# A change to a kernel

A Trainium2 kernel in Tile for eight cores. Each change is traced through the code before it is run; then its result is given, and at the end why.

## The inputs

From the reference program:

~~~python
kernel_name = 'mk_decoder_preln_d1_seqx_r4_d85932'
~~~

The reference program's inputs, by name, type and shape, before any split over the cores:

~~~text
x: bfloat16 [4, 512, 256]
ctx_1024: bfloat16 [4, 64, 256]
L0_attn_query_proj: bfloat16 [16, 16, 256]
L0_attn_key_proj: bfloat16 [16, 16, 256]
L0_attn_value_proj: bfloat16 [16, 64, 256]
L0_attn_output_proj: bfloat16 [256, 16, 64]
L0_xattn_fm_w: bfloat16 [16, 16]
L0_xattn_fm_b: bfloat16 [16]
L0_xattn_fc_w: bfloat16 [256, 512]
L0_xattn_fc_b: bfloat16 [256]
L0_ffn_W_r: bfloat16 [256, 256]
L0_ffn_W_k: bfloat16 [256, 256]
L0_ffn_W_v: bfloat16 [256, 256]
L0_ffn_mu_r: bfloat16 [256]
L0_ffn_mu_k: bfloat16 [256]
~~~

## The kernel

This version passes the check below.

~~~python
import ml_dtypes
import numpy as np
import concourse.bass as bass
from concourse import mybir
from concourse.libnrt import (
    PhysicalAddress,
    get_dma_mask_from_physical,
    logical_to_physical_core_id,
)
F = mybir.ActivationFunctionType
A = mybir.AluOpType
X = mybir.AxisListType.X
BF = mybir.dt.bfloat16
F32 = mybir.dt.float32
HF = mybir.dt.float16
POOL = mybir.EngineType.Pool
B_WO, B_FC, B_WV, B_RK, NB = 0, 8, 12, 14, 22
def input_shard_spec():
    ab = ("core_a", "core_b")
    every = ("core_a", "core_b", "hbm")
    return {
        "x": (ab, None, None),
        "ctx_1024": (ab, None, None),
        "L0_attn_query_proj": (None, "hbm", None),
        "L0_attn_key_proj": ("hbm", None, None),
        "L0_attn_value_proj": ("hbm", None, None),
        "L0_attn_output_proj": (every, None, None),
        "L0_xattn_fc_w": (every, None),
        "L0_ffn_W_r": (every, None),
        "L0_ffn_W_k": (every, None),
        "L0_ffn_W_v": (every, None),
    }
def _peer(arm, rank):
    lg = arm.logical - arm.logical % 8 + rank
    phys = logical_to_physical_core_id(lg % 128, arm.node_id_4, trn_type="TRN2")
    return PhysicalAddress.from_phys(phys), get_dma_mask_from_physical(arm.pa.phys, phys)
def _consts():
    c = np.zeros((128, 128 + 128 + 2 + 8), np.float32)
    i = np.arange(128)
    c[i, i] = 1.0
    c[:, 128:256] = i[:, None] // 16 == i[None, :] // 16
    par = (i // 16) % 2
    c[:, 256] = par == 0
    c[:, 257] = par == 1
    c[:, 258:266] = (i[:, None] // 16 == np.arange(8)[None, :]) / 16.0
    sel = np.zeros((16, 1024), np.float32)
    for h in range(16):
        sel[h, 64 * h : 64 * h + 64] = -1.0
    return c.astype(ml_dtypes.bfloat16), sel.astype(ml_dtypes.bfloat16), np.eye(128, dtype=np.float16)
def kernel(tc, ins, outs):
    nc = tc.nc
    out = outs[0]
    cst_np, sel_np, idh_np = _consts()
    cst_d = nc.inline_tensor(cst_np, name="cst_tab")
    sel_d = nc.inline_tensor(sel_np, name="sel_tab")
    idh_d = nc.inline_tensor(idh_np, name="idh_tab")
    ALL = [list(range(8))]
    with (
        tc.sbuf_pool(name="w", bufs=1) as wp,
        tc.sbuf_pool(name="wk", bufs=2) as kp,
        tc.psum_pool(name="px", bufs=1) as px,
        tc.manual_schedule(),
    ):
        def T(shape, dt, name):
            return wp.tile(shape, dt, name=name)
        xn = T([128, 4, 256], BF, "xn")
        cst = T([128, 266], BF, "cst")
        idh_t = T([128, 128], HF, "idh")
        sel = T([16, 1024], BF, "sel")
        wqk = T([128, 2, 256], BF, "wqk")
        wv = T([128, 4, 256], BF, "wv")
        wn = T([32, NB * 128], HF, "wn")
        wrk = T([32, 2, 256], HF, "wrk")
        mub = T([32, 2, 256], HF, "mub")
        fmw = T([16, 16], BF, "fmw")
        fmb_c = T([16, 1], BF, "fmb_c")
        fmb_r = T([1, 16], BF, "fmb_r")
        fcb = T([1, 256], BF, "fcb")
        ctx2 = T([128, 256], BF, "ctx2")
        xw = T([128, 2, 256], BF, "xw")
        g = T([128, 8, 2, 256], BF, "g")
        win = [T([128, 2, 256], HF, f"win{i}") for i in range(4)]
        all_w = T([128, 8, NB * 32], HF, "all_w")
        mine = T([128, NB * 32], HF, "mine")
        hrecv = T([128, 2], HF, "hrecv")
        hsend = T([128, 2], HF, "hsend")
        eps = T([128, 1], F32, "eps")
        ones = T([1, 128], BF, "ones")
        dum = T([128, 1], F32, "dum")
        zer = T([128, 512], BF, "zer")
        xr = ins["x"][0].rearrange("(t p) d -> p t d", p=128)
        nc.sync.dma_start(out=xn[:, 0:2, :], in_=xr[:, 0:2, :])
        nc.scalar.dma_start(out=xn[:, 2:4, :], in_=xr[:, 2:4, :])
        nc.sync.dma_start(out=wqk[:, 0, :], in_=ins["L0_attn_query_proj"].rearrange("k h d -> h k d"))
        nc.scalar.dma_start(out=wqk[:, 1, :], in_=ins["L0_attn_key_proj"].rearrange("h k d -> (h k) d"))
        nc.sync.dma_start(out=cst[:], in_=cst_d[:, :])
        nc.sync.dma_start(
            out=wv[:],
            in_=ins["L0_attn_value_proj"].rearrange("h v d -> (h v) d").rearrange("(t p) d -> p t d", p=128),
        )
        nc.sync.dma_start(out=idh_t[:], in_=idh_d[:, :])
        nc.gpsimd.dma_start(out=wn[:, 0:1024], in_=ins["L0_attn_output_proj"].rearrange("d h v -> d (h v)"))
        nc.gpsimd.dma_start(out=wn[:, 1024:1536], in_=ins["L0_xattn_fc_w"][:, :])
        nc.gpsimd.dma_start(out=wrk[:, 0, :], in_=ins["L0_ffn_W_r"][:, :])
        nc.gpsimd.dma_start(out=wrk[:, 1, :], in_=ins["L0_ffn_W_k"][:, :])
        nc.gpsimd.dma_start(
            out=mub[:, 0, :], in_=ins["L0_ffn_mu_r"].rearrange("(o p) -> o p", o=1).broadcast_to([32, 256])
        )
        nc.gpsimd.dma_start(
            out=mub[:, 1, :], in_=ins["L0_ffn_mu_k"].rearrange("(o p) -> o p", o=1).broadcast_to([32, 256])
        )
        nc.gpsimd.dma_start(out=wn[:, 1536:1792], in_=ins["L0_ffn_W_v"][:, :])
        nc.sync.dma_start(out=ctx2[0:64, :], in_=ins["ctx_1024"][0])
        nc.sync.dma_start(out=ctx2[64:128, :], in_=ins["ctx_1024"][0])
        nc.sync.dma_start(out=fmw[:], in_=ins["L0_xattn_fm_w"][:, :])
        nc.sync.dma_start(out=fmb_c[:], in_=ins["L0_xattn_fm_b"].rearrange("(p o) -> p o", o=1))
        nc.sync.dma_start(out=fmb_r[:], in_=ins["L0_xattn_fm_b"].rearrange("(o p) -> o p", o=1))
        nc.sync.dma_start(out=fcb[:], in_=ins["L0_xattn_fc_b"].rearrange("(o p) -> o p", o=1))
        nc.sync.dma_start(out=sel[:], in_=sel_d[:, :])
        pid = nc.sync.partition_id()
        half = pid & 1
        nc.sync.dma_start(out=xw[:], in_=ins["x"][0, bass.ds(half * 256, 256), :].rearrange("(t p) d -> p t d", p=128))
        ident = cst[:, 0:128]
        idh = idh_t[:]
        bmask = cst[:, 128:256]
        mk8 = cst[:, 258:266]
        nc.vector.memset(zer[:].bitcast(F32), 0.0)
        nc.vector.memset(eps[:], 1e-5)
        nc.scalar.activation(dum[:], eps[:], F.Abs_reciprocal_sqrt)
        nc.vector.memset(hrecv[:], 0.0)
        nc.vector.memset(ones[:], 1.0)
        nc.vector.memset(g[:].bitcast(F32), 0.0)
        VB = T([128, 8, 2, 33], BF, "VB")
        cc_cm = tc.collective(
            replica_groups=ALL,
            shared_outs=[g[:], hrecv[:], all_w[:]] + [w_[:] for w_ in win],
            sems=8,
        )
        cc = cc_cm.__enter__()
        ps_cm = tc.psum_pool(name="ps", bufs=1)
        pp = ps_cm.__enter__()
        def S(shape=(128, 2, 512), dt=F32, name="s"):
            return pp.tile(list(shape), dt, name=name, tag="s", bufs=3)
        def O(shape=(128, 512), dt=F32, name="o"):
            return pp.tile(list(shape), dt, name=name, tag="o", bufs=1)
        def PX(shape=(128, 512), dt=F32, name="o"):
            return px.tile(list(shape), dt, name=name, tag="x", bufs=1)
        wt = O(name="wt")
        for _ in range(9):
            nc.tensor.matmul(wt[:], zer[:, 0:128], zer[:])
        mv = T([128, 4, 2], F32, "mv")
        rs = T([128, 4], F32, "rs")
        xh = T([128, 4, 256], HF, "xh")
        bn = T([128, 4, 6], F32, "bn")
        wqkT = T([128, 2, 2, 128], HF, "wqkT")
        wvT = T([128, 2, 512], HF, "wvT")
        xT = T([128, 2, 512], HF, "xT")
        tpw = S((128, 2, 2, 128), BF, "tpw")
        for i in range(2):
            for b in range(2):
                nc.tensor.transpose(tpw[:, i, b, :], wqk[:, i, 128 * b : 128 * b + 128], ident)
        for t in range(4):
            nc.vector.bn_stats(bn[:, t, :], xn[:, t, :])
            nc.vector.bn_aggr(mv[:, t, :], bn[:, t, :])
            nc.scalar.activation(rs[:, t : t + 1], mv[:, t, 1:2], F.Abs_reciprocal_sqrt, bias=eps[:])
            if t == 1:
                nc.scalar.copy(wqkT[:], tpw[:])
        tpv = S((128, 2, 512), BF, "tpv")
        for b in range(2):
            for r in range(4):
                nc.tensor.transpose(tpv[:, b, 128 * r : 128 * r + 128], wv[:, r, 128 * b : 128 * b + 128], ident)
        tpx = S((128, 2, 512), HF, "tpx")
        for t in range(4):
            nc.vector.tensor_scalar(
                xh[:, t, :], xn[:, t, :], mv[:, t, 0:1], rs[:, t : t + 1], op0=A.subtract, op1=A.mult
            )
            for b in range(2):
                nc.tensor.transpose(tpx[:, b, 128 * t : 128 * t + 128], xh[:, t, 128 * b : 128 * b + 128], idh)
        nc.scalar.copy(wvT[:], tpv[:])
        nc.vector.tensor_copy(xT[:, 0, :], tpx[:, 0, :])
        nc.scalar.copy(xT[:, 1, :], tpx[:, 1, :])
        mpar = T([128, 2], F32, "mpar")
        nc.vector.tensor_copy(mpar[:], cst[:, 256:258])
        qT = T([128, 512], HF, "qT")
        kM = [T([128, 512], HF, f"kM{i}") for i in range(2)]
        qk = S(name="qk")
        for i in range(2):
            for b in range(2):
                nc.tensor.matmul(qk[:, i, :], wqkT[:, i, b, :], xT[:, b, :], start=b == 0, stop=b == 1)
        nc.scalar.mul(qT[:], qk[:, 0, :], 0.25)
        for c in range(2):
            sl = slice(256 * c, 256 * c + 256)
            nc.vector.tensor_scalar(kM[0][:, sl], qk[:, 1, sl], mpar[:, 0:1], None, op0=A.mult)
        nc.scalar.activation(kM[1][:], qk[:, 1, :], F.Copy, scale=mpar[:, 1:2])
        vN = T([128, 4, 8, 64], HF, "vN")
        def emit_v(t):
            vv = (O if t % 2 == 0 else PX)(name="vv")
            for b in range(2):
                nc.tensor.matmul(
                    vv[:], xT[:, b, 128 * t : 128 * t + 128], wvT[:, b, :], start=b == 0, stop=b == 1
                )
            dst = vN[:, t].rearrange("p h v -> p (h v)")
            if t < 2:
                nc.scalar.copy(dst, vv[:])
            else:
                nc.vector.tensor_copy(dst, vv[:])
        def wsl(blk):
            return all_w[:, :, 32 * blk : 32 * blk + 32]
        WK = T([128, 2, 2, 256], HF, "WK")
        def emit_w_fold():
            wab = wn[:, B_RK * 128 :].rearrange("p (a i c) -> p a i c", a=2, i=2)
            nc.gpsimd.tensor_tensor(wab[:, 0], wrk[:], mub[:], op=A.mult)
            nc.gpsimd.tensor_tensor(wab[:, 1], wrk[:], wab[:, 0], op=A.subtract)
        def emit_w_pack():
            tw = O((128, NB, 32), HF, "tw")
            for j in range(NB):
                nc.tensor.transpose(tw[:, j, :], wn[:, 128 * j : 128 * j + 128], idh[0:32, 0:32])
            nc.scalar.copy(mine[:], tw[:].rearrange("p a b -> p (a b)"))
            cc.remote_dma_broadcast_einops(all_w[:], mine[:], remote_sem=cc.sems[7], repeat="R p f -> S p R f")
        def emit_w_land():
            cc.wait_inc(cc.sems[7], 16, acquire=[all_w[:]])
            for ab in range(2):
                for c in range(2):
                    nc.gpsimd.tensor_copy(
                        WK[:, ab, c, :].rearrange("p (r j) -> p r j", r=8), wsl(B_RK + 4 * ab + 2 + c)
                    )
        BdT = T([128, 128], HF, "BdT")
        bcol = T([128, 2], F32, "bcol")
        KB = T([128, 2, 2, 8, 64], BF, "KB")
        ctxT = T([128, 2, 128], HF, "ctxT")
        KT = T([128, 2, 2, 64], BF, "KT")
        R16 = T([16, 8, 16], BF, "R16")
        FM = T([16, 8, 16], BF, "FM")
        br = T([1, 16, 16], BF, "br")
        def emit_ctx0():
            nc.gpsimd.memset(VB[:], 0.0)
            nc.gpsimd.memset(VB[0:64, :, 0, 32:33], 1.0)
            nc.gpsimd.memset(VB[64:128, :, 1, 32:33], 1.0)
            nc.gpsimd.tensor_copy(R16[:], ident[0:16, 0:16].unsqueeze(1).broadcast_to([16, 8, 16]))
            nc.gpsimd.tensor_copy(FM[:], fmw[:].unsqueeze(1).broadcast_to([16, 8, 16]))
            nc.gpsimd.tensor_copy(br[:], fmb_r[:].unsqueeze(1).broadcast_to([1, 16, 16]))
        def emit_ctx1():
            pc = PX((128, 256), F32, "pc")
            r16 = R16[:].rearrange("p a b -> p (a b)")
            nc.tensor.matmul(pc[:, 0:128], FM[:].rearrange("p a b -> p (a b)"), r16)
            nc.tensor.matmul(pc[:, 128:129], r16, fmb_c[:])
            nc.vector.tensor_tensor(BdT[:], pc[:, 0:128], bmask, op=A.mult)
            nc.vector.tensor_copy(bcol[:, 0:1], pc[:, 128:129])
            nc.vector.tensor_scalar(bcol[:, 1:2], pc[:, 128:129], -1.0, None, op0=A.mult)
            tw = O((128, 2, 128), BF, "tw")
            for b in range(2):
                nc.tensor.transpose(tw[:, b, :], ctx2[:, 128 * b : 128 * b + 128], ident)
            nc.vector.tensor_copy(ctxT[:], tw[:])
        def emit_ctx2():
            zc = PX((128, 512), F32, "zc")
            for b in range(2):
                nc.tensor.matmul(zc[:, 256 + 64 * b : 320 + 64 * b], BdT[:], ctxT[:, b, 0:64])
            for b in range(2):
                zb = zc[:, 128 * b : 128 * b + 128]
                nc.tensor.matmul(zb, ones[:], br[:].rearrange("p a b -> p (a b)")[:, 0:128], start=True, stop=False)
                nc.tensor.matmul(zb, ctxT[:, b, :], BdT[:], start=False, stop=True)
            zk = zc[:, 256:384].rearrange("p (b k) -> p b k", b=2)
            nc.scalar.activation(KT[:, 0], zk, F.Exp, bias=bcol[:, 0:1])
            nc.scalar.activation(KT[:, 1], zk, F.Exp, bias=bcol[:, 1:2], scale=-1.0)
            zv = zc[:, 0:256].rearrange("p (i h e) -> p i h e", i=8, h=2)
            for h in range(2):
                rows = slice(64 * h, 64 * h + 64)
                nc.scalar.activation(VB[rows, :, h, 0:16], zv[rows, :, h, :], F.Exp)
                nc.scalar.activation(VB[rows, :, h, 16:32], zv[rows, :, h, :], F.Exp, scale=-1.0)
        def emit_kb(s):
            for b in range(2):
                nc.gpsimd.tensor_tensor(
                    KB[:, s, b],
                    KT[:, s, b, :].unsqueeze(1).broadcast_to([128, 8, 64]),
                    mk8.unsqueeze(2).broadcast_to([128, 8, 64]),
                    op=A.mult,
                )
        sums = T([128, 8, 4], F32, "sums")
        rec = T([128, 8, 4], F32, "rec")
        nmx = T([128, 8, 4], F32, "nmx")
        vs = T([128, 8, 4, 64], HF, "vs")
        E = [kp.tile([128, 4, 512], HF, name=f"E{i}", tag=f"E{i}", bufs=1) for i in range(3)]
        sc = {}
        def emit_S(gi):
            h, m2 = gi // 2, gi % 2
            rows = slice(32 * (h // 2), 32 * (h // 2) + 32)
            sc[gi] = S(name="sc")
            for j in range(2):
                m = 2 * m2 + j
                nc.tensor.matmul(sc[gi][:, j, :], kM[h % 2][rows, 128 * m : 128 * m + 128], qT[rows, :])
        def emit_max(gi):
            h, m2 = gi // 2, gi % 2
            nc.vector.tensor_reduce(nmx[:, h, 2 * m2 : 2 * m2 + 2], sc[gi][:], op=A.max, axis=X, negate=True)
        def emit_exp(gi):
            h, m2 = gi // 2, gi % 2
            for j in range(2):
                m = 2 * m2 + j
                nc.scalar.activation(
                    E[h % 3][:, m, :], sc[gi][:, j, :], F.Exp, bias=nmx[:, h, m : m + 1],
                    accum_out=sums[:, h, m : m + 1],
                )
        def emit_vs(h, eng, ms=slice(0, 4)):
            n = ms.stop - ms.start
            nc.vector.reciprocal(rec[:, h, ms], sums[:, h, ms])
            eng.tensor_tensor(
                vs[:, h, ms], vN[:, ms, h, :], rec[:, h, ms].unsqueeze(2).broadcast_to([128, n, 64]), op=A.mult
            )
        po = [None]
        def emit_AV(h, ms=(0, 1, 2, 3)):
            hi = h % 2
            if hi == 0 and ms[0] == 0:
                po[0] = O(name="po")
            for m in ms:
                nc.tensor.matmul(
                    po[0][64 * hi : 64 * hi + 64, :], vs[:, h, m, :], E[h % 3][:, m, :], start=m == 0, stop=m == 3
                )
        def emit_send(i):
            oT = kp.tile([128, 512], HF, name="oT")
            if i < 3:
                nc.vector.tensor_copy(oT[:], po[0][:])
            else:
                nc.vector.tensor_copy(oT[:, 0:256], po[0][:, 0:256])
                nc.scalar.copy(oT[:, 256:512], po[0][:, 256:512])
            for arm in tc.SwitchCoreId([POOL]):
                me = arm.logical % 8
                q = me % 2
                pa, mask = _peer(arm, me ^ 1)
                assert mask == 0xFFFF
                cc.remote_dma_fused(
                    [
                        bass.RemoteDMATransfer(
                            dma_engine_mask=mk,
                            src=oT[:, 256 * hf : 256 * hf + 256],
                            dst=bass.Dst(win[i][:, q, :], rid=to.rid, pnc=to.pnc, write_sem=cc.sems[i].sem),
                        )
                        for mk, hf, to in ((0x00FF, 1 - q, pa), (0xFF00, q, arm.pa))
                    ]
                )
        def emit_recv(i):
            cc.wait_inc(cc.sems[i], 16, acquire=[win[i][:]])
        emit_w_fold()
        emit_ctx0()
        emit_S(0)
        emit_S(1)
        emit_max(0)
        emit_v(0)
        emit_v(1)
        emit_exp(0)
        emit_max(1)
        emit_S(2)
        emit_exp(1)
        emit_max(2)
        emit_v(2)
        emit_v(3)
        emit_w_pack()
        for gi in range(2, 16):
            h = gi // 2
            if gi + 1 < 16:
                emit_S(gi + 1)
            if gi == 15:
                emit_vs(7, nc.vector, slice(0, 2))
            if gi % 2 == 0:
                emit_vs(h - 1, nc.gpsimd if h != 7 else nc.vector)
            emit_exp(gi)
            if gi + 1 < 16:
                emit_max(gi + 1)
            if gi % 2 == 0:
                emit_AV(h - 1)
                if h % 2 == 0:
                    emit_send(h // 2 - 1)
            if gi == 15:
                emit_AV(7, (0, 1))
            if gi == 4:
                emit_ctx1()
            elif gi == 6:
                emit_w_land()
                emit_ctx2()
                emit_kb(0)
            elif gi == 8:
                emit_kb(1)
            if gi == 10:
                emit_recv(0)
            elif gi == 14:
                emit_recv(1)
        emit_vs(7, nc.vector, slice(2, 4))
        nc.scalar.activation(dum[:], sums[:, 7, 3:4], F.Abs_reciprocal_sqrt)
        emit_AV(7, (2, 3))
        emit_send(3)
        emit_recv(2)
        emit_recv(3)
        x1 = px.tile([128, 2, 256], F32, name="x1", tag="x", bufs=1)
        for t in range(2):
            nc.tensor.matmul(x1[:, t, :], ident, xw[:, t, :], start=t == 0, stop=False, skip_group_check=True)
        for i in range(4):
            for t in (1, 0):
                for q in range(2):
                    nc.tensor.matmul(
                        x1[:, t, :].rearrange("p (r j) -> p r j", r=8),
                        win[i][:, q, 128 * t : 128 * t + 128], wsl(B_WO + 4 * q + i),
                        start=False, stop=(i == 3 and q == 1), skip_group_check=True,
                    )
        ps_cm.__exit__(None, None, None)
        pq_cm = tc.psum_pool(name="pq", bufs=1)
        pq = pq_cm.__enter__()
        def S2(shape, dt, name):
            return pq.tile(list(shape), dt, name=name, tag="s2", bufs=2)
        def O2(shape, dt, name):
            return pq.tile(list(shape), dt, name=name, tag="o2", bufs=3)
        TT = (1, 0)
        def layernorm(dst):
            mv_ = kp.tile([128, 2, 2], F32, name="mvp")
            rs_ = kp.tile([128, 2], F32, name="rsp")
            bn_ = kp.tile([128, 2, 6], F32, name="bnp")
            for t in TT:
                nc.vector.bn_stats(bn_[:, t, :], x1[:, t, :])
                nc.vector.bn_aggr(mv_[:, t, :], bn_[:, t, :])
                nc.scalar.activation(rs_[:, t : t + 1], mv_[:, t, 1:2], F.Abs_reciprocal_sqrt, bias=eps[:])
            for t in TT:
                nc.vector.tensor_scalar(
                    dst[t][:], x1[:, t, :], mv_[:, t, 0:1], rs_[:, t : t + 1], op0=A.subtract, op1=A.mult
                )
            return rs_
        xq = [T([128, 256], HF, f"xq{t}") for t in range(2)]
        rs2 = layernorm(xq)
        nc.scalar.activation(dum[:], rs2[:, 0:1], F.Exp, scale=-1.0)
        Q, sn, st, mxT, ET, u = {}, {}, {}, {}, {}, {}
        qTt = {}
        for t in TT:
            tq = O2((128, 2, 128), HF, "tq")
            for b in range(2):
                nc.tensor.transpose(tq[:, b, :], xq[t][:, 128 * b : 128 * b + 128], idh)
            qTt[t] = kp.tile([128, 2, 128], HF, name="qTt")
            nc.vector.tensor_copy(qTt[t][:], tq[:])
        for t in TT:
            zq = O2((128, 2, 128), F32, "zq")
            nc.tensor.matmul(zq[:].rearrange("p a b -> p (a b)"), BdT[:], qTt[t][:].rearrange("p a b -> p (a b)"))
            Q[t] = kp.tile([128, 2, 2, 128], BF, name="Q")
            nc.scalar.activation(Q[t][:, 0], zq[:], F.Exp, bias=bcol[:, 0:1])
            nc.scalar.activation(Q[t][:, 1], zq[:], F.Exp, bias=bcol[:, 1:2], scale=-1.0)
            sn[t] = S2((128, 2, 512), F32, "sn")
            for b in range(2):
                for s in range(2):
                    nc.tensor.matmul(
                        sn[t][:, b, :], Q[t][:, s, b, :], KB[:, s, b].rearrange("p h k -> p (h k)"),
                        start=s == 0, stop=s == 1,
                    )
        mx = {}
        for t in TT:
            mx[t] = kp.tile([128, 16], BF, name="mx")
            nc.vector.tensor_reduce(mx[t][:], sn[t][:].rearrange("p b (h k) -> p (b h) k", k=64), op=A.max, axis=X)
            tm = O2((16, 128), BF, "tm")
            nc.tensor.transpose(tm[:], mx[t][:], ident)
            mxT[t] = kp.tile([16, 128], BF, name="mxT")
            nc.scalar.copy(mxT[t][:], tm[:])
            st[t] = S2((128, 8, 128), F32, "st")
            for i in range(8):
                b, c = i // 4, 128 * (i % 4)
                for s in range(2):
                    nc.tensor.matmul(
                        st[t][:, i, :], KB[:, s, b].rearrange("p h k -> p (h k)")[:, c : c + 128], Q[t][:, s, b, :],
                        start=s == 0, stop=False,
                    )
                nc.tensor.matmul(st[t][:, i, :], sel[:, 128 * i : 128 * i + 128], mxT[t][:], start=False, stop=True)
            ET[t] = kp.tile([128, 8, 128], BF, name="ET")
            nc.scalar.activation(ET[t][:], st[t][:], F.Exp)
        for t in TT:
            u = S2((128, 2, 512), F32, "u")
            for i in range(8):
                c = 66 * (i % 4)
                nc.tensor.matmul(
                    u[:, i // 4, c : c + 66], ET[t][:, i, :], VB[:, i].rearrange("p h f -> p (h f)"),
                    start=True, stop=True, skip_group_check=True,
                )
            ru = kp.tile([128, 2, 8], F32, name="ru")
            ob = kp.tile([128, 2, 8, 32], BF, name="ob")
            uv = u[:, :, 0:264].rearrange("p b (h f) -> p b h f", f=33)
            nc.vector.reciprocal(ru[:], uv[:, :, :, 32])
            for b in range(2):
                nc.vector.tensor_tensor(
                    ob[:, b], uv[:, b, :, 0:32], ru[:, b].unsqueeze(2).broadcast_to([128, 8, 32]), op=A.mult
                )
            to = O2((128, 4, 128), BF, "to")
            obf = ob[:].rearrange("p b h f -> p (b h f)")
            for c in range(4):
                nc.tensor.transpose(to[:, c, :], obf[:, 128 * c : 128 * c + 128], ident)
            oTt = kp.tile([128, 4, 128], BF, name="oTt")
            nc.vector.tensor_copy(oTt[:], to[:])
            nc.tensor.matmul(x1[:, t, :], ones[:], fcb[:], start=False, stop=False, skip_group_check=True)
            for c in range(4):
                nc.tensor.matmul(
                    x1[:, t, :].rearrange("p (r j) -> p r j", r=8), oTt[:, c, :], wsl(B_FC + c),
                    start=False, stop=c == 3, skip_group_check=True,
                )
        nc.scalar.activation(dum[:], ET[0][:, 0, 0:1], F.Abs_reciprocal_sqrt, bias=eps[:])
        rs3 = layernorm(xq)
        nc.scalar.activation(dum[:], rs3[:, 0:1], F.Tanh)
        xp = T([128, 2, 257], HF, "xp")
        for t in TT:
            tq = O2((128, 2, 128), HF, "tq")
            for b in range(2):
                nc.tensor.transpose(tq[:, b, :], xq[t][:, 128 * b : 128 * b + 128], idh)
            nc.vector.tensor_copy(xp[:, :, 1 + 128 * t : 129 + 128 * t], tq[:])
            if t == 1:
                nc.vector.tensor_copy(hsend[:], tq[:, :, 127])
                for arm in tc.SwitchCoreId([POOL]):
                    me = arm.logical % 8
                    if me % 2 == 0:
                        pa, mask = _peer(arm, me ^ 1)
                        cc.remote_dma(
                            hrecv[:], hsend[:], remote_sem=cc.sems[4], pid=pa.pnc, routing_id=pa.rid,
                            dma_engine_mask=mask,
                        )
                    else:
                        cc.wait_inc(cc.sems[4], 16, acquire=[hrecv[:]])
        nc.vector.tensor_copy(xp[:, :, 0], hrecv[:])
        y = T([128, 2, 256], BF, "y")
        kt = S2((128, 2, 2, 128), F32, "kt")
        rn = S2((128, 2, 256), F32, "rn")
        for t in TT:
            cur = slice(1 + 128 * t, 129 + 128 * t)
            prv = slice(128 * t, 128 + 128 * t)
            for d in range(2):
                n = 0
                for ab, sl in ((0, cur), (1, prv)):
                    for c in range(2):
                        nc.tensor.matmul(
                            kt[:, t, d, :], WK[:, ab, c, 128 * d : 128 * d + 128], xp[:, c, sl],
                            start=n == 0, stop=n == 3,
                        )
                        n += 1
            n = 0
            for ab, sl in ((0, cur), (1, prv)):
                for c in range(2):
                    nc.tensor.matmul(
                        rn[:, t, :].rearrange("p (r j) -> p r j", r=8), xp[:, c, sl], wsl(B_RK + 4 * ab + c),
                        start=n == 0, stop=n == 3,
                    )
                    n += 1
            kr = kp.tile([128, 2, 128], F32, name="kr")
            nc.scalar.activation(kr[:], kt[:, t], F.Relu, scale=0.5**0.5)
            ka = kp.tile([128, 2, 128], BF, name="ka")
            nc.scalar.activation(ka[:], kr[:], F.Square)
            th = kp.tile([128, 256], F32, name="th")
            nc.scalar.activation(th[:], rn[:, t, :], F.Tanh, scale=0.5)
            kv = O2((128, 256), F32, "kv")
            for d in range(2):
                nc.tensor.matmul(
                    kv[:].rearrange("p (r j) -> p r j", r=8), ka[:, d, :], wsl(B_WV + d), start=d == 0, stop=d == 1
                )
            tmp = kp.tile([128, 256], F32, name="tmp")
            nc.vector.scalar_tensor_tensor(tmp[:], th[:], 1.0, kv[:], op0=A.add, op1=A.mult)
            nc.vector.tensor_tensor(y[:, t, :], tmp[:], x1[:, t, :], op=A.add)
            for arm in tc.SwitchCoreId([POOL]):
                me = arm.logical % 8
                pa, mask = _peer(arm, 0)
                cc.remote_dma(
                    g[:, me, t, :], y[:, t, :], remote_sem=cc.sems[5 + t], pid=pa.pnc, routing_id=pa.rid,
                    dma_engine_mask=mask,
                )
        for t in TT:
            for arm in tc.SwitchCoreId([POOL]):
                me = arm.logical % 8
                if me == 0:
                    tot = 0
                    for r in range(8):
                        src, _ = _peer(arm, r)
                        tot += bin(get_dma_mask_from_physical(src.phys, arm.pa.phys)).count("1")
                    cc.wait_inc(cc.sems[5 + t], tot, acquire=[g[:, :, t, :]])
            nc.sync.dma_start(
                out=out.rearrange("b (h t p) d -> p (b h) t d", h=2, p=128)[:, :, t, :], in_=g[:, :, t, :]
            )
        pq_cm.__exit__(None, None, None)
        cc_cm.__exit__(None, None, None)
~~~

## The check

Each version is built for the chip and then run in the instruction-level simulator with its race detector on. The run must end, and the outputs must be finite and agree with the reference within bounds. A version can fail by a data race, a semaphore race, a deadlock, NaN or inf, wrong values, a read of memory that it has not written, or a refusal by the build. The simulator fills memory that was never written with NaN and refuses most reads of bytes that still belong to an earlier tile. Tile gives a tile its slot at its first write; tiles of one tag take their slots in the order in which the code first writes them, while other ready work may be reordered; a deadlock over slots is found when the kernel is built.

## Change 1, to the kernel above

~~~diff
--- before.py
+++ after.py
@@ -35,14 +35,15 @@
     phys = logical_to_physical_core_id(lg % 128, arm.node_id_4, trn_type="TRN2")
     return PhysicalAddress.from_phys(phys), get_dma_mask_from_physical(arm.pa.phys, phys)
 def _consts():
-    c = np.zeros((128, 128 + 128 + 2 + 8), np.float32)
+    c = np.zeros((128, 128 + 128 + 2 + 4 + 1), np.float32)
     i = np.arange(128)
     c[i, i] = 1.0
     c[:, 128:256] = i[:, None] // 16 == i[None, :] // 16
     par = (i // 16) % 2
     c[:, 256] = par == 0
     c[:, 257] = par == 1
-    c[:, 258:266] = (i[:, None] // 16 == np.arange(8)[None, :]) / 16.0
+    c[:, 258:262] = ((i[:, None] // 16) % 4 == np.arange(4)[None, :]) / 16.0
+    c[:, 262] = np.where(i < 64, 1.0, -1.0)
     sel = np.zeros((16, 1024), np.float32)
     for h in range(16):
         sel[h, 64 * h : 64 * h + 64] = -1.0
@@ -64,7 +65,7 @@
         def T(shape, dt, name):
             return wp.tile(shape, dt, name=name)
         xn = T([128, 4, 256], BF, "xn")
-        cst = T([128, 266], BF, "cst")
+        cst = T([128, 263], BF, "cst")
         idh_t = T([128, 128], HF, "idh")
         sel = T([16, 1024], BF, "sel")
         wqk = T([128, 2, 256], BF, "wqk")
@@ -91,14 +92,14 @@
         xr = ins["x"][0].rearrange("(t p) d -> p t d", p=128)
         nc.sync.dma_start(out=xn[:, 0:2, :], in_=xr[:, 0:2, :])
         nc.scalar.dma_start(out=xn[:, 2:4, :], in_=xr[:, 2:4, :])
+        nc.sync.dma_start(out=cst[:], in_=cst_d[:, :])
+        nc.scalar.dma_start(out=wqk[:, 1, :], in_=ins["L0_attn_key_proj"].rearrange("h k d -> (h k) d"))
         nc.sync.dma_start(out=wqk[:, 0, :], in_=ins["L0_attn_query_proj"].rearrange("k h d -> h k d"))
-        nc.scalar.dma_start(out=wqk[:, 1, :], in_=ins["L0_attn_key_proj"].rearrange("h k d -> (h k) d"))
-        nc.sync.dma_start(out=cst[:], in_=cst_d[:, :])
+        nc.sync.dma_start(out=idh_t[:], in_=idh_d[:, :])
         nc.sync.dma_start(
             out=wv[:],
             in_=ins["L0_attn_value_proj"].rearrange("h v d -> (h v) d").rearrange("(t p) d -> p t d", p=128),
         )
-        nc.sync.dma_start(out=idh_t[:], in_=idh_d[:, :])
         nc.gpsimd.dma_start(out=wn[:, 0:1024], in_=ins["L0_attn_output_proj"].rearrange("d h v -> d (h v)"))
         nc.gpsimd.dma_start(out=wn[:, 1024:1536], in_=ins["L0_xattn_fc_w"][:, :])
         nc.gpsimd.dma_start(out=wrk[:, 0, :], in_=ins["L0_ffn_W_r"][:, :])
@@ -123,13 +124,12 @@
         ident = cst[:, 0:128]
         idh = idh_t[:]
         bmask = cst[:, 128:256]
-        mk8 = cst[:, 258:266]
+        mk4 = cst[:, 258:262]
         nc.vector.memset(zer[:].bitcast(F32), 0.0)
         nc.vector.memset(eps[:], 1e-5)
         nc.scalar.activation(dum[:], eps[:], F.Abs_reciprocal_sqrt)
         nc.vector.memset(hrecv[:], 0.0)
         nc.vector.memset(ones[:], 1.0)
-        nc.vector.memset(g[:].bitcast(F32), 0.0)
         VB = T([128, 8, 2, 33], BF, "VB")
         cc_cm = tc.collective(
             replica_groups=ALL,
@@ -145,9 +145,11 @@
             return pp.tile(list(shape), dt, name=name, tag="o", bufs=1)
         def PX(shape=(128, 512), dt=F32, name="o"):
             return px.tile(list(shape), dt, name=name, tag="x", bufs=1)
-        wt = O(name="wt")
-        for _ in range(9):
-            nc.tensor.matmul(wt[:], zer[:, 0:128], zer[:])
+        wt = PX(name="wt")
+        def warm(n):
+            for _ in range(n):
+                nc.tensor.matmul(wt[:], zer[:, 0:128], zer[:])
+        warm(6)
         mv = T([128, 4, 2], F32, "mv")
         rs = T([128, 4], F32, "rs")
         xh = T([128, 4, 256], HF, "xh")
@@ -155,32 +157,45 @@
         wqkT = T([128, 2, 2, 128], HF, "wqkT")
         wvT = T([128, 2, 512], HF, "wvT")
         xT = T([128, 2, 512], HF, "xT")
-        tpw = S((128, 2, 2, 128), BF, "tpw")
-        for i in range(2):
-            for b in range(2):
-                nc.tensor.transpose(tpw[:, i, b, :], wqk[:, i, 128 * b : 128 * b + 128], ident)
-        for t in range(4):
+        def stats(t):
             nc.vector.bn_stats(bn[:, t, :], xn[:, t, :])
+        def aggr(t):
             nc.vector.bn_aggr(mv[:, t, :], bn[:, t, :])
             nc.scalar.activation(rs[:, t : t + 1], mv[:, t, 1:2], F.Abs_reciprocal_sqrt, bias=eps[:])
-            if t == 1:
-                nc.scalar.copy(wqkT[:], tpw[:])
+        tpx = S((128, 2, 512), HF, "tpx")
+        def apply(t):
+            nc.vector.tensor_scalar(
+                xh[:, t, :], xn[:, t, :], mv[:, t, 0:1], rs[:, t : t + 1], op0=A.subtract, op1=A.mult
+            )
+            for b in range(2):
+                nc.tensor.transpose(tpx[:, b, 128 * t : 128 * t + 128], xh[:, t, 128 * b : 128 * b + 128], idh)
+        tpw = S((128, 2, 2, 128), BF, "tpw")
+        for i in (1, 0):
+            for b in range(2):
+                nc.tensor.transpose(tpw[:, i, b, :], wqk[:, i, 128 * b : 128 * b + 128], ident)
+        stats(0)
+        stats(1)
+        aggr(0)
+        stats(2)
+        aggr(1)
+        nc.scalar.copy(wqkT[:], tpw[:])
+        stats(3)
+        aggr(2)
+        apply(0)
+        aggr(3)
+        nc.scalar.activation(dum[:], rs[:, 3:4], F.Exp, scale=-1.0)
+        apply(1)
+        apply(2)
+        warm(2)
+        apply(3)
+        nc.vector.tensor_copy(xT[:, 0, :], tpx[:, 0, :])
+        nc.scalar.copy(xT[:, 1, :], tpx[:, 1, :])
+        mpar = T([128, 2], F32, "mpar")
+        nc.vector.tensor_copy(mpar[:], cst[:, 256:258])
         tpv = S((128, 2, 512), BF, "tpv")
         for b in range(2):
             for r in range(4):
                 nc.tensor.transpose(tpv[:, b, 128 * r : 128 * r + 128], wv[:, r, 128 * b : 128 * b + 128], ident)
-        tpx = S((128, 2, 512), HF, "tpx")
-        for t in range(4):
-            nc.vector.tensor_scalar(
-                xh[:, t, :], xn[:, t, :], mv[:, t, 0:1], rs[:, t : t + 1], op0=A.subtract, op1=A.mult
-            )
-            for b in range(2):
-                nc.tensor.transpose(tpx[:, b, 128 * t : 128 * t + 128], xh[:, t, 128 * b : 128 * b + 128], idh)
-        nc.scalar.copy(wvT[:], tpv[:])
-        nc.vector.tensor_copy(xT[:, 0, :], tpx[:, 0, :])
-        nc.scalar.copy(xT[:, 1, :], tpx[:, 1, :])
-        mpar = T([128, 2], F32, "mpar")
-        nc.vector.tensor_copy(mpar[:], cst[:, 256:258])
         qT = T([128, 512], HF, "qT")
         kM = [T([128, 512], HF, f"kM{i}") for i in range(2)]
         qk = S(name="qk")
@@ -188,9 +203,9 @@
             for b in range(2):
                 nc.tensor.matmul(qk[:, i, :], wqkT[:, i, b, :], xT[:, b, :], start=b == 0, stop=b == 1)
         nc.scalar.mul(qT[:], qk[:, 0, :], 0.25)
-        for c in range(2):
-            sl = slice(256 * c, 256 * c + 256)
-            nc.vector.tensor_scalar(kM[0][:, sl], qk[:, 1, sl], mpar[:, 0:1], None, op0=A.mult)
+        nc.vector.tensor_scalar(kM[0][:], qk[:, 1, :], mpar[:, 0:1], None, op0=A.mult)
+        nc.scalar.copy(wvT[:, 0, :], tpv[:, 0, :])
+        nc.vector.tensor_copy(wvT[:, 1, :], tpv[:, 1, :])
         nc.scalar.activation(kM[1][:], qk[:, 1, :], F.Copy, scale=mpar[:, 1:2])
         vN = T([128, 4, 8, 64], HF, "vN")
         def emit_v(t):
@@ -224,15 +239,17 @@
                     nc.gpsimd.tensor_copy(
                         WK[:, ab, c, :].rearrange("p (r j) -> p r j", r=8), wsl(B_RK + 4 * ab + 2 + c)
                     )
-        BdT = T([128, 128], HF, "BdT")
-        bcol = T([128, 2], F32, "bcol")
-        KB = T([128, 2, 2, 8, 64], BF, "KB")
+        B2 = T([128, 2, 2, 64], HF, "B2")
+        bcol = T([128, 1], F32, "bcol")
+        sgn = T([128, 1], F32, "sgn")
+        KB = T([128, 4, 4, 64], BF, "KB")
         ctxT = T([128, 2, 128], HF, "ctxT")
-        KT = T([128, 2, 2, 64], BF, "KT")
+        KT = T([128, 4, 64], BF, "KT")
         R16 = T([16, 8, 16], BF, "R16")
         FM = T([16, 8, 16], BF, "FM")
         br = T([1, 16, 16], BF, "br")
         def emit_ctx0():
+            nc.gpsimd.tensor_copy(sgn[:], cst[:, 262:263])
             nc.gpsimd.memset(VB[:], 0.0)
             nc.gpsimd.memset(VB[0:64, :, 0, 32:33], 1.0)
             nc.gpsimd.memset(VB[64:128, :, 1, 32:33], 1.0)
@@ -244,37 +261,42 @@
             r16 = R16[:].rearrange("p a b -> p (a b)")
             nc.tensor.matmul(pc[:, 0:128], FM[:].rearrange("p a b -> p (a b)"), r16)
             nc.tensor.matmul(pc[:, 128:129], r16, fmb_c[:])
-            nc.vector.tensor_tensor(BdT[:], pc[:, 0:128], bmask, op=A.mult)
-            nc.vector.tensor_copy(bcol[:, 0:1], pc[:, 128:129])
-            nc.vector.tensor_scalar(bcol[:, 1:2], pc[:, 128:129], -1.0, None, op0=A.mult)
+            for s in range(2):
+                nc.vector.scalar_tensor_tensor(
+                    B2[:, :, s, :], pc[:, 0:128].rearrange("p (g e) -> p g e", g=2), 1.0 - 2 * s,
+                    bmask.rearrange("p (g e) -> p g e", g=2), op0=A.mult, op1=A.mult,
+                )
+            nc.vector.tensor_tensor(bcol[:], pc[:, 128:129], sgn[:], op=A.mult)
             tw = O((128, 2, 128), BF, "tw")
             for b in range(2):
                 nc.tensor.transpose(tw[:, b, :], ctx2[:, 128 * b : 128 * b + 128], ident)
             nc.vector.tensor_copy(ctxT[:], tw[:])
         def emit_ctx2():
             zc = PX((128, 512), F32, "zc")
-            for b in range(2):
-                nc.tensor.matmul(zc[:, 256 + 64 * b : 320 + 64 * b], BdT[:], ctxT[:, b, 0:64])
+            for gq in range(4):
+                nc.tensor.matmul(
+                    zc[:, 256 + 64 * gq : 320 + 64 * gq], B2[:, gq % 2].rearrange("p s e -> p (s e)"),
+                    ctxT[:, gq // 2, 0:64],
+                )
             for b in range(2):
                 zb = zc[:, 128 * b : 128 * b + 128]
                 nc.tensor.matmul(zb, ones[:], br[:].rearrange("p a b -> p (a b)")[:, 0:128], start=True, stop=False)
-                nc.tensor.matmul(zb, ctxT[:, b, :], BdT[:], start=False, stop=True)
-            zk = zc[:, 256:384].rearrange("p (b k) -> p b k", b=2)
-            nc.scalar.activation(KT[:, 0], zk, F.Exp, bias=bcol[:, 0:1])
-            nc.scalar.activation(KT[:, 1], zk, F.Exp, bias=bcol[:, 1:2], scale=-1.0)
+                nc.tensor.matmul(
+                    zb.rearrange("p (g e) -> p g e", g=2), ctxT[:, b, :], B2[:, :, 0, :], start=False, stop=True
+                )
+            nc.scalar.activation(KT[:].rearrange("p g k -> p (g k)"), zc[:, 256:512], F.Exp, bias=bcol[:])
             zv = zc[:, 0:256].rearrange("p (i h e) -> p i h e", i=8, h=2)
             for h in range(2):
                 rows = slice(64 * h, 64 * h + 64)
                 nc.scalar.activation(VB[rows, :, h, 0:16], zv[rows, :, h, :], F.Exp)
                 nc.scalar.activation(VB[rows, :, h, 16:32], zv[rows, :, h, :], F.Exp, scale=-1.0)
-        def emit_kb(s):
-            for b in range(2):
-                nc.gpsimd.tensor_tensor(
-                    KB[:, s, b],
-                    KT[:, s, b, :].unsqueeze(1).broadcast_to([128, 8, 64]),
-                    mk8.unsqueeze(2).broadcast_to([128, 8, 64]),
-                    op=A.mult,
-                )
+        def emit_kb(gq):
+            nc.gpsimd.tensor_tensor(
+                KB[:, gq],
+                KT[:, gq, :].unsqueeze(1).broadcast_to([128, 4, 64]),
+                mk4.unsqueeze(2).broadcast_to([128, 4, 64]),
+                op=A.mult,
+            )
         sums = T([128, 8, 4], F32, "sums")
         rec = T([128, 8, 4], F32, "rec")
         nmx = T([128, 8, 4], F32, "nmx")
@@ -341,45 +363,47 @@
         emit_w_fold()
         emit_ctx0()
         emit_S(0)
+        emit_max(0)
         emit_S(1)
-        emit_max(0)
+        emit_max(1)
         emit_v(0)
         emit_v(1)
-        emit_exp(0)
-        emit_max(1)
-        emit_S(2)
-        emit_exp(1)
-        emit_max(2)
-        emit_v(2)
-        emit_v(3)
-        emit_w_pack()
-        for gi in range(2, 16):
+        for gi in range(16):
             h = gi // 2
-            if gi + 1 < 16:
-                emit_S(gi + 1)
+            if gi + 2 < 16:
+                emit_S(gi + 2)
             if gi == 15:
                 emit_vs(7, nc.vector, slice(0, 2))
-            if gi % 2 == 0:
+            if gi % 2 == 0 and h > 0:
                 emit_vs(h - 1, nc.gpsimd if h != 7 else nc.vector)
+            if gi % 4 == 1 and gi > 1:
+                emit_send(h // 2 - 1)
             emit_exp(gi)
-            if gi + 1 < 16:
-                emit_max(gi + 1)
-            if gi % 2 == 0:
+            if gi + 2 < 16:
+                emit_max(gi + 2)
+            if gi % 2 == 0 and h > 0:
                 emit_AV(h - 1)
-                if h % 2 == 0:
-                    emit_send(h // 2 - 1)
             if gi == 15:
                 emit_AV(7, (0, 1))
-            if gi == 4:
+            if gi == 0:
+                emit_v(2)
+                emit_v(3)
+            elif gi == 1:
+                emit_w_pack()
+            elif gi == 3:
                 emit_ctx1()
             elif gi == 6:
+                emit_ctx2()
+            elif gi == 7:
+                emit_kb(0)
+                emit_kb(1)
+            elif gi == 9:
+                emit_kb(2)
+                emit_kb(3)
+            elif gi == 10:
+                emit_recv(0)
+            elif gi == 11:
                 emit_w_land()
-                emit_ctx2()
-                emit_kb(0)
-            elif gi == 8:
-                emit_kb(1)
-            if gi == 10:
-                emit_recv(0)
             elif gi == 14:
                 emit_recv(1)
         emit_vs(7, nc.vector, slice(2, 4))
@@ -405,7 +429,11 @@
         def S2(shape, dt, name):
             return pq.tile(list(shape), dt, name=name, tag="s2", bufs=2)
         def O2(shape, dt, name):
-            return pq.tile(list(shape), dt, name=name, tag="o2", bufs=3)
+            return pq.tile(list(shape), dt, name=name, tag="o2", bufs=2)
+        wt2 = pq.tile([128, 512], F32, name="wt2", tag="wt2", bufs=1)
+        def warm2(n):
+            for _ in range(n):
+                nc.tensor.matmul(wt2[:], zer[:, 0:128], zer[:])
         TT = (1, 0)
         def layernorm(dst):
             mv_ = kp.tile([128, 2, 2], F32, name="mvp")
@@ -423,8 +451,8 @@
         xq = [T([128, 256], HF, f"xq{t}") for t in range(2)]
         rs2 = layernorm(xq)
         nc.scalar.activation(dum[:], rs2[:, 0:1], F.Exp, scale=-1.0)
-        Q, sn, st, mxT, ET, u = {}, {}, {}, {}, {}, {}
-        qTt = {}
+        Q, sn, st, mxT, ET, mx, qTt = {}, {}, {}, {}, {}, {}, {}
+        warm2(6)
         for t in TT:
             tq = O2((128, 2, 128), HF, "tq")
             for b in range(2):
@@ -432,35 +460,37 @@
             qTt[t] = kp.tile([128, 2, 128], HF, name="qTt")
             nc.vector.tensor_copy(qTt[t][:], tq[:])
         for t in TT:
-            zq = O2((128, 2, 128), F32, "zq")
-            nc.tensor.matmul(zq[:].rearrange("p a b -> p (a b)"), BdT[:], qTt[t][:].rearrange("p a b -> p (a b)"))
-            Q[t] = kp.tile([128, 2, 2, 128], BF, name="Q")
-            nc.scalar.activation(Q[t][:, 0], zq[:], F.Exp, bias=bcol[:, 0:1])
-            nc.scalar.activation(Q[t][:, 1], zq[:], F.Exp, bias=bcol[:, 1:2], scale=-1.0)
-            sn[t] = S2((128, 2, 512), F32, "sn")
-            for b in range(2):
-                for s in range(2):
-                    nc.tensor.matmul(
-                        sn[t][:, b, :], Q[t][:, s, b, :], KB[:, s, b].rearrange("p h k -> p (h k)"),
-                        start=s == 0, stop=s == 1,
-                    )
-        mx = {}
-        for t in TT:
+            zq = O2((128, 4, 128), F32, "zq")
+            for gq in range(4):
+                nc.tensor.matmul(zq[:, gq, :], B2[:, gq % 2].rearrange("p s e -> p (s e)"), qTt[t][:, gq // 2, :])
+            Q[t] = kp.tile([128, 4, 128], BF, name="Q")
+            nc.scalar.activation(Q[t][:], zq[:], F.Exp, bias=bcol[:])
+        warm2(1)
+        for t in TT:
+            sn[t] = S2((128, 4, 256), F32, "sn")
+            for gq in range(4):
+                nc.tensor.matmul(sn[t][:, gq, :], Q[t][:, gq, :], KB[:, gq].rearrange("p h k -> p (h k)"))
+            nc.tensor.matmul(x1[:, t, :], ones[:], fcb[:], start=False, stop=False, skip_group_check=True)
             mx[t] = kp.tile([128, 16], BF, name="mx")
-            nc.vector.tensor_reduce(mx[t][:], sn[t][:].rearrange("p b (h k) -> p (b h) k", k=64), op=A.max, axis=X)
+            nc.vector.tensor_reduce(mx[t][:], sn[t][:].rearrange("p g (h k) -> p (g h) k", k=64), op=A.max, axis=X)
+        warm2(4)
+        for t in TT:
+            st[t] = S2((128, 8, 128), F32, "st")
+            for i in range(8):
+                c = 128 * (i % 2)
+                nc.tensor.matmul(
+                    st[t][:, i, :], KB[:, i // 2].rearrange("p h k -> p (h k)")[:, c : c + 128], Q[t][:, i // 2, :],
+                    start=i % 4 == 0, stop=False, skip_group_check=True,
+                )
             tm = O2((16, 128), BF, "tm")
             nc.tensor.transpose(tm[:], mx[t][:], ident)
             mxT[t] = kp.tile([16, 128], BF, name="mxT")
             nc.scalar.copy(mxT[t][:], tm[:])
-            st[t] = S2((128, 8, 128), F32, "st")
             for i in range(8):
-                b, c = i // 4, 128 * (i % 4)
-                for s in range(2):
-                    nc.tensor.matmul(
-                        st[t][:, i, :], KB[:, s, b].rearrange("p h k -> p (h k)")[:, c : c + 128], Q[t][:, s, b, :],
-                        start=s == 0, stop=False,
-                    )
-                nc.tensor.matmul(st[t][:, i, :], sel[:, 128 * i : 128 * i + 128], mxT[t][:], start=False, stop=True)
+                nc.tensor.matmul(
+                    st[t][:, i, :], sel[:, 128 * i : 128 * i + 128], mxT[t][:], start=False, stop=True,
+                    skip_group_check=True,
+                )
             ET[t] = kp.tile([128, 8, 128], BF, name="ET")
             nc.scalar.activation(ET[t][:], st[t][:], F.Exp)
         for t in TT:
@@ -475,17 +505,16 @@
             ob = kp.tile([128, 2, 8, 32], BF, name="ob")
             uv = u[:, :, 0:264].rearrange("p b (h f) -> p b h f", f=33)
             nc.vector.reciprocal(ru[:], uv[:, :, :, 32])
-            for b in range(2):
-                nc.vector.tensor_tensor(
-                    ob[:, b], uv[:, b, :, 0:32], ru[:, b].unsqueeze(2).broadcast_to([128, 8, 32]), op=A.mult
-                )
+            nc.vector.tensor_tensor(
+                ob[:], uv[:, :, :, 0:32], ru[:].unsqueeze(3).broadcast_to([128, 2, 8, 32]), op=A.mult
+            )
+            warm2(2)
             to = O2((128, 4, 128), BF, "to")
             obf = ob[:].rearrange("p b h f -> p (b h f)")
             for c in range(4):
                 nc.tensor.transpose(to[:, c, :], obf[:, 128 * c : 128 * c + 128], ident)
             oTt = kp.tile([128, 4, 128], BF, name="oTt")
             nc.vector.tensor_copy(oTt[:], to[:])
-            nc.tensor.matmul(x1[:, t, :], ones[:], fcb[:], start=False, stop=False, skip_group_check=True)
             for c in range(4):
                 nc.tensor.matmul(
                     x1[:, t, :].rearrange("p (r j) -> p r j", r=8), oTt[:, c, :], wsl(B_FC + c),
@@ -495,6 +524,7 @@
         rs3 = layernorm(xq)
         nc.scalar.activation(dum[:], rs3[:, 0:1], F.Tanh)
         xp = T([128, 2, 257], HF, "xp")
+        warm2(6)
         for t in TT:
             tq = O2((128, 2, 128), HF, "tq")
             for b in range(2):
@@ -558,7 +588,7 @@
                     dma_engine_mask=mask,
                 )
         for t in TT:
-            for arm in tc.SwitchCoreId([POOL]):
+            for arm in tc.SwitchCoreId([POOL, mybir.EngineType.SP]):
                 me = arm.logical % 8
                 if me == 0:
                     tot = 0
@@ -566,8 +596,8 @@
                         src, _ = _peer(arm, r)
                         tot += bin(get_dma_mask_from_physical(src.phys, arm.pa.phys)).count("1")
                     cc.wait_inc(cc.sems[5 + t], tot, acquire=[g[:, :, t, :]])
-            nc.sync.dma_start(
-                out=out.rearrange("b (h t p) d -> p (b h) t d", h=2, p=128)[:, :, t, :], in_=g[:, :, t, :]
-            )
+                    nc.sync.dma_start(
+                        out=out.rearrange("b (h t p) d -> p (b h) t d", h=2, p=128)[:, :, t, :], in_=g[:, :, t, :]
+                    )
         pq_cm.__exit__(None, None, None)
         cc_cm.__exit__(None, None, None)
~~~

### Trace

1. The hunks in order.
- `_consts`, `cst`: 263 columns, `mk4` at 258:262, a sign column at 262.
- DMA loads reordered on the sync queue.
- The `g` memset removed.
- `wt` moves from tag "o" to tag "x"; `warm(6)` and `warm(2)`.
- Prologue reordered: `tpw`, `tpx`, `tpv`, `qk` in tag "s" (3 slots of 2 banks); the `wvT` copy split over two engines.
- `BdT` becomes `B2` [128,2,2,64]; `bcol` one column; `sgn` new; `KB` and `KT` indexed by `gq` 0..3.
- Main loop: `gi` from 0, scores two ahead, `emit_send` at `gi % 4 == 1`, `emit_ctx1` at 3, `emit_ctx2` at 6, `emit_kb` at 7 and 9, `emit_w_land` at 11.
- Tail: "o2" from 3 slots to 2, new `wt2`, regrouped `zq`, `sn`, `st`, one `ob` multiply.
- The last wait switches POOL and SP; the output DMA runs on core 0 only.

2. Constants. 128+128+2+4+1 = 263, equal to the tile width. Column 262 is +1 below row 64 and -1 from there. `sgn` is written by `nc.gpsimd.tensor_copy(sgn[:], cst[:, 262:263])` in `emit_ctx0`, before `emit_ctx1` reads it. It is an SBUF-to-SBUF copy, legal on GpSimd.

3. Is `g` read anywhere unwritten? The readers are now only inside `if me == 0:`, after `cc.wait_inc(cc.sems[5 + t], tot, acquire=[g[:, :, t, :]])`. Each of eight cores writes `g[:, me, t, :]`, so all eight slices of a `t` are filled by the remote DMAs that the wait counts. The other cores never read `g`. The removed memset takes no needed wait with it.

4. `wt` in tag "x", one slot. `warm(6)` and `warm(2)` both precede `emit_v(1)`, whose `PX` tile is the next of the tag. Nothing reads `wt`, and its last write comes before `vv`'s first. The tag then goes `vv`(1), `vv`(3), `pc`, `zc`, `x1`. Each is drained by a copy or activation emitted before the next tile's first write.

5. Tag "s". First writes are `tpw`, `tpx`, `tpv`, `qk`, `sc[0]`, `sc[1]`, and so on. `qk` takes `tpw`'s slot after `nc.scalar.copy(wqkT[:], tpw[:])`. `sc[0]` takes `tpx`'s after the two `xT` copies. `sc[1]` takes `tpv`'s after both `wvT` copies, which stand before the scores. At `gi` 0, `sc[2]` takes `qk`'s slot, freed by `qT`, `kM[0]`, `kM[1]`. At `gi` 7, `sc[9]` needs `sc[6]`'s slot, freed by `emit_exp(6)` one trip earlier. At `gi` 13, `sc[15]` needs `sc[12]`, also past. Six banks here plus one each for "o" and "x" make eight. No cycle in this tag.

6. Tag "o", one slot: `pp.tile(list(shape), dt, name=name, tag="o", bufs=1)`. By hand:
- Before the loop: `emit_v(0)` writes `vv`, copied by scalar.
- `gi` 0: `emit_v(2)` writes `vv`, copied by vector.
- `gi` 1: `emit_w_pack` writes `tw`, 22×32×2 = 1408 bytes, copied into `mine`.
- `gi` 2: `h` = 1, so `emit_AV(0)` runs `po[0] = O(name="po")` and writes rows 0:64.
- `gi` 3: `emit_ctx1()` runs `tw = O((128, 2, 128), BF, "tw")`, transposes `ctx2` into it, and copies it to `ctxT`.
- `gi` 4: `h` = 2, so `emit_AV(1)` writes rows 64:128 of the same `po[0]`, since `hi` = 1 makes no new tile.
- `gi` 5: `emit_send(0)` reads `po[0]` into `oT`.

7. Can the `tw` of `gi` 3 get a slot? The only "o" slot belongs to `po` from `gi` 2. `po` is released after all its accessors, and two of them stand later in the code: the matmuls of `emit_AV(1)` and the copy `nc.vector.tensor_copy(oT[:], po[0][:])`. The transposes into `tw` and the matmuls of `emit_AV(1)` are both TensorE work. In written order, the transposes wait for a release that needs matmuls queued behind them.

In the passing code `emit_ctx1` stood at `gi == 4`, after `emit_AV(1)` and after `emit_send(0)`, so `po` was drained. The change moved it one trip earlier, into the window in which the accumulator is half filled, and the send one trip later.

8. Could reordering rescue it? `emit_AV(1)` needs `vs[:, 1]` and `E[1]`, neither of which depends on `tw`, so a scheduler free to lift those matmuls past the blocked transposes would escape. But the whole body is inside `tc.manual_schedule()`, whose name and hand-placed `warm` calls point to the written order. The Trainium skill's page on PSUM says matmuls start and complete in program order, so the engine itself will not lift the later ones. The cycle stands: `tw` on `po`'s release, `po`'s release on `emit_AV(1)`, `emit_AV(1)` behind `tw` on TensorE.

9. The other sends. At `gi` 9 and 13, `emit_send(1)` and `emit_send(2)` read `po` before the next `emit_AV` with `hi` = 0, at 10 and 14. No "o" tile comes between. The conflict is at `gi` 3 alone.

10. `B2` algebra. `B2[:, g, s, :]` is the masked block times 1 or -1. Flattened over s and e it gives 128 output rows, 64 positive and 64 negated. `bcol` = bias times `sgn` matches those rows, because the bias has period 16. `mk4` selects head (i//16)%4 in both halves, so the contraction sums both signs as before. The in0 of `scalar_tensor_tensor` is PSUM and in1 is SBUF, so there is one PSUM tensor input.

11. `st` with `start=i % 4 == 0`. Four blocks of 128 fp32 fill one bank, so `i` = 0 and 4 clear each bank's written bits, and 1..3 and 5..7 then overwrite. The later `sel` matmuls find bits set and add. The Trainium skill's PSUM page gives this idiom for groups on disjoint columns. In `sn`, two starts share a bank, but each group is a single matmul and clearing bits leaves the data.

12. Tail banks: "s2" 2×2, "o2" 2, `wt2` 1, `x1` 1, eight in all. "o2" order is `tq`, `tq`, `zq`, `zq`, `tm`, `tm`, `to`, `to`, each read before the second next. `st[1]` takes `sn[1]`'s slot after its max. The `fcb` matmul into `x1` only adds and is earlier than before. No fault.

13. `emit_w_land` at 11 precedes the first `wsl` reader after the loop. The GpSimd waits at 10, 11 and 14 are for sends emitted on trips no later than 9, so they form no cross-core ring.

14. Weighing. The arithmetic, banks and output path hold. The slot cycle at `gi` 3 does not depend on timing if the written order is kept, and it would be met while slots are assigned, before any simulation. The only doubt is whether blocked work may be overtaken. The forecast is a deadlock over the single "o" slot.

Verdict before the run: it deadlocks (chance of passing: 17 in 100).

### Result

The version deadlocked.

~~~text
concourse.bass_interp.DeadlockException: Deadlock detected!
Tile tw_356 (needed by I-357, InstMatmult from kernel.py::272) is waiting for a slot of tag 'o' of pool 'ps' (bufs=1); all of that tag's slots are held by po_339.
If the tiles on a line above must be live at the same time, raise bufs= for their tag or give some of them another tag.
Core 0, ins I-358, InstMatmult from kernel.py::272 deadlocked waiting for instruction I-357, InstMatmult from kernel.py::272 to start in instruction I-358
Core 0, ins I-359, InstTensorCopy from kernel.py::273 deadlocked waiting for instruction I-357, InstMatmult from kernel.py::272 to complete in instruction I-359
Core 0, ins I-359, InstTensorCopy from kernel.py::273 deadlocked waiting for instruction I-358, InstMatmult from kernel.py::272 to complete in instruction I-359
Core 0, ins I-361, InstMatmult from kernel.py::312 deadlocked waiting for instruction I-358, InstMatmult from kernel.py::272 to start in instruction I-361
Core 0, ins I-362, InstMatmult from kernel.py::312 deadlocked waiting for instruction I-361, InstMatmult from kernel.py::312 to start in instruction I-362
Core 0, ins I-363, InstReciprocal from kernel.py::326 deadlocked waiting for instruction I-359, InstTensorCopy from kernel.py::273 to start in instruction I-363
Core 0, ins I-364, InstTensorTensor from kernel.py::327 deadlocked waiting for instruction I-363, InstReciprocal from kernel.py::326 to complete in instruction I-364
Core 0, ins I-367, InstTensorReduce from kernel.py::315 deadlocked waiting for instruction I-361, InstMatmult from kernel.py::312 to complete in instruction I-367
Core 0, ins I-367, InstTensorReduce from kernel.py::315 deadlocked waiting for instruction I-362, InstMatmult from kernel.py::312 to complete in instruction I-367
Core 0, ins I-367, InstTensorReduce from kernel.py::315 deadlocked waiting for instruction I-363, InstReciproc
~~~

## Trying a fix

Steps 6 and 7 found this fault. `tw_356` is the `tw` that `emit_ctx1()` transposes `ctx2` into on trip 3, and `po_339` is the accumulator opened on trip 2, the only holder of tag 'o' (bufs=1). A repair must put `emit_ctx1()` after `emit_send(0)` on trip 5 and before trip 6 opens another `po`.

~~~diff
--- before.py
+++ after.py
@@ -391,5 +391,5 @@
             elif gi == 1:
                 emit_w_pack()
-            elif gi == 3:
+            elif gi == 5:
                 emit_ctx1()
             elif gi == 6:
~~~

On trip 5 both halves of `po` are complete and `emit_send(0)` has copied it, so `tw` gets the slot and the copy to `ctxT` frees it before `emit_AV(2)`. `pc` is also drained before `zc` on trip 6, and `B2`, `bcol` and `ctxT` still precede `emit_ctx2`. No space is added. The remaining risk is a fault that the deadlock hid: the regrouped tail, the single `ob` multiply, or the output written by core 0 alone. Chance of passing: 84 in 100.

The patched version passed the check.

The run confirms that the context block fits between `emit_send(0)` and the next `po`, and that no fault was hidden behind the deadlock; the patched version was not run on a chip. The patch cures the fault and gives up trip 3 for `emit_ctx1`. "A repair must put" is too strong: the block fits on trip 1 too, or its `tw` could take tag "x" after `pc` is read out.

## Why change 1 failed

The deciding rule is that a slot is released only after every accessor of its tile, in whatever trip that accessor stands; the message applies it by naming the holder of the one slot. Before the change, `emit_ctx1` followed both `emit_AV(1)` and `emit_send(0)` at `gi` 4, so `po` was drained. The build stops while the instructions are being ordered, so no program exists and nothing reaches a chip.

The trace in hindsight. Steps 6 and 7 decided it, and the patched version bears them out. Step 8 leaned on a guess about `tc.manual_schedule()`; the message settles it, since I-361, a score matmul, waits for I-358 to start, so the blocked transposes were not overtaken.

Step 4 is false in "Each is drained by a copy or activation": `pc` is drained by two `scalar_tensor_tensor` and one `tensor_tensor`. Step 13 is false in "The GpSimd waits at 10, 11 and 14": by default `cc.wait_inc` executes nothing and holds no engine; later users of the acquired buffers wait. At 11 those include the GpSimd copies into `WK`; at 10 and 14 GpSimd waits for nothing, since the readers of `win` are TensorE matmuls after the loop. Step 12's "o2" list stops at `to`; two `tq` and two `kv` follow. No second fault was named, and none showed.

To carry over. When a block that allocates from a one-slot tag, or the last read of that tag's tile, is moved to another loop trip, list the tag's first writes and last accesses trip by trip, and check that no new tile's first write stands before an access of the earlier tile that is queued behind that write or behind work that waits for it. An accumulator filled over two trips and then copied out is one case: both its second half and its copy count.
